# A change to a kernel

A Trainium2 kernel in raw Bass. Each change is traced through the code before it is run; then its result is given, and at the end why.

## The kernel

This version passes the check below. Parts that the changes do not touch are left out, as marked.

~~~python
import concourse.bass as bass
from concourse import mybir
import itertools
from contextlib import ExitStack
F32 = mybir.dt.float32
F32R = mybir.dt.float32r
I32 = mybir.dt.int32
BF16 = mybir.dt.bfloat16
ALU = mybir.AluOpType
ACT = mybir.ActivationFunctionType
AX_X = mybir.AxisListType.X
PE, DVE, ACTE = mybir.EngineType.PE, mybir.EngineType.DVE, mybir.EngineType.Activation
P = 128
class Steps:
    def __init__(self, eng, sem):
        self.eng, self.sem, self.n = eng, sem, 0
    def then(self, ins):
        ins.then_inc(self.sem, 1)
        self.n += 1
        self.eng.wait_ge(self.sem, self.n)
def macaron_kernel(nc, x_in, w_q12, w_k12, w_v, lq1, lk1, lq2, lk2, Wr, br, W1, b1, W2, b2, gamma, beta, out):
    BATCHES, S, D = x_in.shape
    E, F, _ = W1.shape
    TB = S // P
    NT = BATCHES * TB
    N = BATCHES * S
    FC = F // P
    PAIRS = 2 * TB
    GB = BATCHES // 2
    GN = GB * S
    REGION = GN + P
    ROW = D + 1
    GSLOTS = 2 * GN // P + E - 1
    SLOTS = 2 * GSLOTS
    RING = 16
# ... lines 36 to 40 left out
    assert D == P and S == TB * P and F % P == 0 and SLOTS % 2 == 0 and FC % 2 == 0 and TB % QG == 0
    rows = [nc.dram_tensor(f"rows{g}", [E * REGION + P, ROW], F32).ap() for g in range(2)]
# ... lines 43 to 46 left out
    with ctx:
        def sb(name, cols, dt=F32, parts=P):
            return ctx.enter_context(nc.sbuf_tensor(name, [parts, cols], dt))
        def sem(name):
            return ctx.enter_context(nc.semaphore(name))
        banks = ctx.enter_context(nc.psum_tensor("banks", [P, 8 * 512], F32))
        def bank(i, a=0, b=512):
            return banks[:, i * 512 + a:i * 512 + b]
        x = sb("x", NT * D)
        tgt = sb("tgt", NT * D)
        W2_AT, B1_AT, B2_AT = F, F + FC * D, F + FC * D + FC
# ... lines 58 to 64 left out
        ident, ones, upper = sb("ident", P), sb("ones", P), sb("upper", P)
# ... lines 66 to 70 left out
        rowbuf = sb("rowbuf", 2 * TB * 2 * ROW)
        dest = sb("dest", NT * 2, I32)
        G = E * TB
        lg, eq, oh1, oh2, cnt, pos = (sb(n, G) for n in ("lg", "eq", "oh1", "oh2", "cnt", "pos"))
        run = lg
        first, segm = sb("first", G), sb("segm", G)
# ... lines 77 to 90 left out
        idx, ids_f = lent_p(SLOTS, I32), lent_p(GSLOTS)
# ... lines 92 to 100 left out
        block_at = sb("block_at", SLOTS, I32, parts=1)
        row_of = sb("row_of", SLOTS, I32, parts=1)
        padrows = sb("padrows", ROW)
        xn = [sb(f"xn{i}", TB * D) for i in range(2)]
        sum_r = sb("sum_r", TB * D)
        xnTh, xnTl = sb("xnTh", S, F32R), sb("xnTl", S, F32R)
        tgtT = sum_r
        xmh, xml = sb("xmh", 2 * S, F32R), sb("xml", 2 * S, F32R)
        qkw, qkwT = xn[0][:, 0:4 * D], xn[0][:, 4 * D:8 * D]
        scratch = sb("scratch", 13 * S)
        p1 = [scratch[:, i * S:(i + 1) * S] for i in range(3)]
        p2 = [scratch[:, (3 + i) * S:(4 + i) * S] for i in range(2)]
        ATT = 13 * S // 2
        dT = [scratch[:, ATT + i * S:ATT + (i + 1) * S] for i in range(2)]
        osb, osq, xnT = (scratch[:, ATT + i * S:ATT + (i + 1) * S] for i in range(2, 5))
        xnb, vb = xn
        mr = scratch[:, 23 * S // 2:25 * S // 2]
        at = [0]
# ... lines 119 to 126 stand in the diff
        def lent_z(n):
            zat[0] += n
            return zb[0:1, zat[0] - n:zat[0]]
        assert pat[0] <= 2 * TB * 2 * ROW and PAIRS * D * 2 == IP * P
        cmp1, wr, b1r = zb[:, 0:E * GT], zb[0:E, 0:D], zb[0:E * FC, D:2 * D]
        lows = zb[:, :].bitcast(BF16)
# ... lines 133 to 139 stand in the diff
        nb = sb("nb", 2 * TB)
        l1, l2 = sb("l1", TB), sb("l2", TB)
        cc = sb("cc", TB)
        ss, so = sb("ss", TB), sb("so", TB)
        (router_loaded, router_ready, w_loaded, small_loaded, masks_made, pool_step, dve_step, wT_ps, w1_sb, w2_sb, wr_ps,
         lam_in, lam_ps, lam_exp, ln_stats, ln_rstd, rows_ready, rows_copied, tgtT_ps, tgtT_sb, logits_ps, lg_read,
         gap_ready, gap_exp, cnt_ready, prefix_ps, slots_ready, table_ready, pads_sent,
         xT_ps, xT_sb, hT_ps, hT_sb, y_ps, y_sb,
         z_used, xn_ready, xnT_ps, xnTh_sb, xnTl_sb, qkT_ps, qkT_sb, M_ps, M_sb, xm_ps, xmh_sb, xml_sb,
         s_ps, nb_ready, p_ready, diff_ready, dT_ps, dT_sb, xnT_sb, v_ps, v_sb, o_ps, values_added, beta_added,
         ss_ready, so_ready, weighted, scaled, x_done, stored) = (sem(n) for n in (
            "router_loaded", "router_ready", "w_loaded", "small_loaded", "masks_made", "pool_step", "dve_step", "wT_ps",
            "w1_sb", "w2_sb", "wr_ps", "lam_in", "lam_ps", "lam_exp", "ln_stats", "ln_rstd", "rows_ready",
            "rows_copied", "tgtT_ps", "tgtT_sb", "logits_ps", "lg_read", "gap_ready", "gap_exp", "cnt_ready",
            "prefix_ps", "slots_ready", "table_ready", "pads_sent", "xT_ps", "xT_sb",
            "hT_ps", "hT_sb", "y_ps", "y_sb", "z_used", "xn_ready",
            "xnT_ps", "xnTh_sb", "xnTl_sb", "qkT_ps", "qkT_sb", "M_ps", "M_sb", "xm_ps", "xmh_sb", "xml_sb",
            "s_ps", "nb_ready", "p_ready", "diff_ready", "dT_ps", "dT_sb", "xnT_sb", "v_ps", "v_sb", "o_ps",
            "values_added", "beta_added", "ss_ready", "so_ready", "weighted", "scaled", "x_done", "stored"))
        zs_loaded = [sem(f"zs_loaded{b}") for b in range(BATCHES)]
        zs_rest = [sem(f"zs_rest{b}") for b in range(GB, BATCHES)]
        counts_ready = sem("counts_ready")
        x_first, half_stats, half_rstd, half_turned, root_ready = (sem(n) for n in ("x_first", "half_stats", "half_rstd", "half_turned", "root_ready"))
        low_ready, ids_ready, ids_ps, idx_ready = (sem(n) for n in ("low_ready", "ids_ready", "ids_ps", "idx_ready"))
        xrows_sent = [sem(f"xrows_sent{g}") for g in range(2)]
        cc_ready = sem("cc_ready")
        summed, gained, whole = sem("summed"), sem("gained"), sem("whole")
        last_done = sem("last_done")
        hT_first = sem("hT_first")
        x_loaded = [sem(f"x_loaded{b}") for b in range(BATCHES)]
        xt_loaded = [sem(f"xt_loaded{r}") for r in range(RING)]
        rows_sent = [sem(f"rows_sent{par}") for par in range(2)]
        went_by = sem("went_by")
        z_loaded = [sem(f"z_loaded{h}") for h in range(2)]
        z1_loaded = [sem(f"z1_loaded{h}") for h in range(2)]
        came_or_sent = [sem(f"came_or_sent{r}") for r in range(RING)]
        y_written = [sem(f"y_written{r}") for r in range(RING)]
        x_v = x_in.rearrange("b (p j) d -> b p (j d)", p=P)
        out_v = out.rearrange("b (p j) d -> b p (j d)", p=P)
        results_v = results.rearrange("(b p j) d -> b p (j d)", p=P, b=BATCHES)
        row_places = [t.rearrange("p (j k r) -> p j k r", j=TB, k=2)
                      for t in (rowbuf[:, 0:TB * 2 * ROW], rowbuf[:, TB * 2 * ROW:])]
        xrows_v = xrows.rearrange("(p t) d -> p (t d)", p=P)
        def pair_bank(g):
            return 5 if g == 0 else 7
        def routed(a):
            return a - BATCHES + GB
# ... lines 187 to 201 stand in the diff
        rs, nm = ([t[:, i * TB:(i + 1) * TB] for i in range(LN)] for t in (rss, nms))
        blocks_v = blocks[:, :].rearrange("p (e c) -> p e c", e=E)
        dest_v = dest[:, :].rearrange("p (t k) -> p t k", k=2)
        assert BATCHES == 4
        slot_v = slot[:, :].rearrange("p (a j k) -> p a j k", a=BATCHES, k=2)
        xt_v = xt.rearrange("p (r c) -> p r c", r=RING)
        def by_expert(t):
            return t[:, :].rearrange("p (e t) -> p e t", e=E)
        def by_tile(t):
            return t[:, :].rearrange("p (e t) -> p t e", e=E)
        def over_experts(t):
            return t[:, 0:TB].unsqueeze(2).broadcast_to([P, TB, E])
        def over_tiles(t):
            return t[:, :].unsqueeze(2).broadcast_to([P, E, TB])
        def expert_offset(eng, s):
            _, values = nc.values_load_multi_w_load_instructions(
                block_at[0:1, s:s + 1], engines=[eng], min_val=0, max_val=(E - 1) * BLOCK,
                skip_runtime_bounds_check_because="VectorE clamps the table to the last expert")
            return values[0]
        def sent(T, r):
            return 16 * -(-(T - r) // RING)
        def y_gone(T):
            r = T % RING
            return (y_written[r], sent(T, r)) if T - RING < SLOTS else (came_or_sent[r], sent(T, r))
# ... lines 226 to 231 stand in the diff
        GATHER_AT = GSLOTS + 1
        MERGE_AT = GATHER_AT + 9
        WRITTEN_AT = GSLOTS + 3
        MERGING = {0: 2, 1: 1, 2: 2, 3: 1} | {8 + i: 1 + i % 2 for i in range(14)}
        STATS_AT, TURN_AT = 0, 8
        CHOOSE_AT = TURN_AT + 3
        XN_AT = SLOTS - 4
        ROWS_AT = 16
        LAST_AT, LAST_BY = GSLOTS + 9, 9
        def halves_of(tiles):
            return range(tiles * TB // 2, (tiles + 1) * TB // 2)
        def sum_bank(b, h):
            return bank(2 + 2 * (b - GB) + h)
        def out_bank(b, h):
            return bank((0, 1, 6)[2 * (b - GB) + h])
        def choose_tile(b):
            return 0 if b == BATCHES - 1 else 3
        def place_tile(b):
            return 2 if b == BATCHES - 1 else 5
        def wait_apart(eng, *waits):
            for sem, v in waits:
                eng.wait_ge(sem, v)
# ... lines 254 to 256 left out
        def _(sp):
# ... lines 258 to 275 left out
            def pad(g, e):
                at = sp.value_load(carry_i[0:1, g * E + e:g * E + e + 1], min_val=0, max_val=E * REGION)
                sp.dma_start(rows[g][bass.ds(at, P), :], padrows[:, :]).then_inc(pads_sent, 16)
# ... lines 279 to 287 left out
            def load(s):
                T, g = SLOTS + s, s // GSLOTS
                r = T % RING
                at = sp.value_load(row_of[0:1, s:s + 1], min_val=0, max_val=E * REGION)
                wait_apart(sp, (xT_ps, T - RING + 1))
                wait_apart(sp, y_gone(T))
                sp.dma_start(xt[:, r * ROW:(r + 1) * ROW], rows[g][bass.ds(at, P), :]).then_inc(xt_loaded[r], 16)
            def write_y(s):
                r = s % RING
                wait_apart(sp, (y_sb, s + 1))
                sp.dma_start(yrows[s // GSLOTS][s % GSLOTS * P:(s % GSLOTS + 1) * P, :], ys[:, r * D:(r + 1) * D]).then_inc(y_written[r], 16)
            def all_sent(g):
                for r in range(RING):
                    sp.wait_ge(came_or_sent[r], sent(SLOTS + GSLOTS * (g + 1), r))
            for s in range(SLOTS):
# ... lines 303 to 308 left out
            for s in range(SLOTS):
# ... lines 310 to 316 left out
                if s == GSLOTS + RING - 1:
# ... lines 318 to 337 left out
        def _(pool):
            steps = Steps(pool, pool_step)
            pool.memset(ident[:, :], 0.0)
# ... lines 341 to 349 left out
            pool.iota(dest[:, :], [[2 * S, BATCHES], [2, TB], [1, 2]], base=0, channel_multiplier=2 * TB)
            pool.iota(base[:, :], [[REGION, E]], base=0, channel_multiplier=0, allow_small_or_imprecise_dtypes=True)
            pool.iota(first[:, :], [[-1, E], [0, TB]], base=E, channel_multiplier=0, allow_small_or_imprecise_dtypes=True)
            pool.iota(tile128[:, :], [[P, GT]], base=0, channel_multiplier=0, allow_small_or_imprecise_dtypes=True)
            steps.then(pool.iota(sidx[:, :], [[1, GSLOTS]], base=0, channel_multiplier=0, allow_small_or_imprecise_dtypes=True))
            pool.affine_select(out=ident[:, :], in_=ident[:, :], compare_op=ALU.not_equal, fill=1.0, base=0,
# ... lines 356 to 365 left out
            pool.iota(padrows[:, D:ROW].bitcast(I32), [[0, 1]], base=2 * N, channel_multiplier=1)
# ... lines 367 to 377 left out
            def gather_x(T):
                r = T % RING
                if T % GSLOTS == 0:
                    wait_apart(pool, (idx_ready, T // GSLOTS + 1), (xrows_sent[T // GSLOTS], 16 * GB), (wT_ps, 2 * E))
                if T >= RING:
                    wait_apart(pool, (xT_ps, T - RING + 1))
                pool.indirect_dma_start(xt_v[:, r, 0:D], None, xrows, bass.IndirectOffsetOnAxis(idx[:, T:T + 1], 0)).then_inc(came_or_sent[r], 16)
# ... lines 385 to 391 left out
            def gather(b, pieces):
                for i in pieces:
# ... lines 394 to 398 left out
                    if i % TB == 0 and b >= 2:
                        wait_apart(pool, (z_used, 2 * (b - 2) + h + 1))
                    pool.indirect_dma_start(z[:, i * D:(i + 1) * D], None, yrows[b // GB],
                                            bass.IndirectOffsetOnAxis(slot[:, b * PAIRS + i:b * PAIRS + i + 1], 0)).then_inc(loaded, 16)
            def all_written(g):
                for r in range(RING):
                    wait_apart(pool, (y_written[r], sent(GSLOTS * (g + 1), r)))
            def send(s):
                T = SLOTS + s
                r = T % RING
                wait_apart(pool, (y_sb, T + 1))
                pool.indirect_dma_start(results, bass.IndirectOffsetOnAxis(xt_v[:, r, D:ROW].bitcast(I32), 0),
                                        ys[:, r * D:(r + 1) * D], None, bounds_check=2 * N - 1,
# ... lines 412 to 422 left out
            for s in range(WRITTEN_AT):
                wait_apart(pool, (xT_ps, s + 1))
# ... lines 425 to 440 left out
            for T in range(ahead + 8, SLOTS):
# ... lines 442 to 487 left out
            assert n == 4 * BATCHES - 1, n
# ... lines 489 to 492 left out
            for s in range(SLOTS):
# ... lines 494 to 504 left out
        def _(act):
# ... lines 506 to 508 left out
            def weights(experts):
                for g in experts:
                    act.wait_ge(wT_ps, 2 * g + 1)
                    act.activation(blocks_v[:, g, 0:F], bank(g % 2), ACT.Copy).then_inc(w1_sb, 1)
                    act.wait_ge(wT_ps, 2 * g + 2)
                    act.activation(blocks_v[:, g, W2_AT:W2_AT + F], bank(2 + g % 2), ACT.Copy).then_inc(w2_sb, 1)
# ... lines 515 to 533 left out
            def make_xn(b, n, tiles=range(TB)):
                ins = normalise(lambda j: xnb[:, j * D:(j + 1) * D], x[:, b * TB * D:(b + 1) * TB * D], n, tiles)
                if tiles[-1] == TB - 1 or b == 0 and tiles[-1] == TB // 2 - 1:
                    ins.then_inc(xn_ready, 1)
            def copy_rows(b):
                act.wait_ge(rows_ready, 2 * (BATCHES + b + 1))
                rb = rows_of(b)[:, :, 0, 0:D]
                act.activation(rows_of(b)[:, :, 1, 0:D], rb, ACT.Copy)
                act.activation(tgt[:, b * TB * D:(b + 1) * TB * D].rearrange("p (j d) -> p j d", j=TB), rb, ACT.Copy).then_inc(rows_copied, 1)
            def copy_tgtT(a, i):
                act.wait_ge(tgtT_ps, 2 * a + i + 1)
                source = bank(7 if a >= BATCHES else (6, 0)[i])
                act.activation(tgtT[:, i * 512:(i + 1) * 512], source, ACT.Copy).then_inc(tgtT_sb, 2 if a < GB else 1)
            def pair_gap(g):
                act.wait_ge(gap_ready, g + 1)
                act.activation(ex[:, 0:TP], ex[:, 0:TP], ACT.Exp).then_inc(gap_exp, 1)
            def gap(a):
                act.wait_ge(gap_ready, routed(a) + 1)
# ... lines 552 to 580 stand in the diff
            def copy_xm(b):
                for m in range(4):
                    act.wait_ge(xm_ps, 4 * b + m + 1)
                    act.activation(xmh[:, m * 512:(m + 1) * 512], bank(m), ACT.Copy).then_inc(xmh_sb, 1)
            def copy_xnT_whole(b):
                act.wait_ge(xnTl_sb, b + 2)
                act.activation(xnT, banks[:, 4 * 512:6 * 512], ACT.Copy).then_inc(xnT_sb, 1)
            def copy_first_xnT(h):
                c = slice(h * 512, (h + 1) * 512)
                act.wait_ge(xnT_ps, h + 1)
                act.activation(xnTh[:, c], bank(7), ACT.Copy).then_inc(xnTh_sb, 1)
            def copy_first_whole(h):
                act.wait_ge(xnTl_sb, h + 1)
                act.activation(xnT[:, h * 512:(h + 1) * 512], bank(7), ACT.Copy).then_inc(xnT_sb, 1)
            def copy_v(b):
                act.wait_ge(v_ps, b + 1)
                act.activation(vb[:, :], banks[:, 4 * 512:6 * 512], ACT.Copy).then_inc(v_sb, 1)
            def dT_copy(b, i):
# ... lines 599 to 602 left out
                act.activation(dT[t % 2], banks[:, 4 * 512:6 * 512], ACT.Copy).then_inc(dT_sb, 1)
            def take_o(b, i):
# ... lines 605 to 608 left out
                act.activation(osb[:, c], bank(6, 0, D), ACT.Copy)
                act.activation(osq[:, c], bank(6, 0, D), ACT.Square, scale=(OUT_GAIN / D) ** 0.5, accum_out=ss[:, i:i + 1]).then_inc(ss_ready, 1)
            def attention(b, n):
# ... lines 612 to 626 left out
                for i in range(TB):
                    if last and not after and i == 6:
                        copy_tgtT(a, 0)
                    if b == 0 and i == 0:
                        for r in range(RING):
                            act.wait_ge(y_written[r], sent(SLOTS, r))
# ... lines 633 to 687 left out
            def weigh(f, tiles):
# ... lines 689 to 691 left out
                for j in tiles:
                    c = (f * TB + j) * 2
                    ins = act.activation(sums[f][:, j * D:(j + 1) * D], zs[f][:, 2 * j * D:(2 * j + 1) * D], ACT.Copy, scale=wts[:, c:c + 1])
# ... lines 695 to 708 left out
            root(1, (ln_stats, 2))
            copy_tgtT(0, 1)
            for h in range(2):
                first_rows(1, halves_of(h))
            root(2, (ln_stats, 3))
            copy_tgtT(1, 1)
            for h in range(2):
                first_rows(2, halves_of(h))
            root(3, (ln_stats, 4))
            for i in range(2):
                copy_tgtT(2, i)
            for h in range(2):
                first_rows(3, halves_of(h))
            pair_gap(0)
            for i in range(2):
                copy_tgtT(3, i)
            weights(range(E))
            act.wait_ge(lam_ps, 1)
# ... lines 727 to 737 stand in the diff
                    make_xn(0, n, range(j, j + 2))
                if s in (XN_AT, XN_AT + 3):
                    copy_first_xnT((s - XN_AT) // 3)
                if s == XN_AT + 1:
                    copy_first_whole(0)
            copy_xm(0)
            copy_first_whole(1)
            n += 2
# ... lines 746 to 752 stand in the diff
                    make_rows(b, n, range(j, j + 4))
                if s in (TURN_AT, TURN_AT + 1):
                    copy_tgtT(a, s - TURN_AT)
                if s == TURN_AT + 3:
# ... lines 757 to 763 stand in the diff
                    if 0 <= weight < 4:
                        weigh(f, range(2 * weight, 2 * weight + 2))
                    scale = s - LAST_AT - 18 - LAST_BY * f
                    if 0 <= scale < 2:
                        rescale(f, range(4 * scale, 4 * scale + 4))
            def give(b, h):
                i = 2 * (b - GB) + h
                act.wait_ge(whole, i + 1)
                act.activation(x[:, b * TB * D + h * TB * D // 2:][:, 0:TB * D // 2], out_bank(b, h), ACT.Copy).then_inc(x_done, 1)
            weigh(2, halves_of(0))
            weigh(2, halves_of(1))
            weigh(3, halves_of(0))
            rescale(2, halves_of(0))
            weigh(3, halves_of(1))
            rescale(2, halves_of(1))
            give(2, 0)
            rescale(3, halves_of(0))
            give(2, 1)
            give(3, 0)
        @block.tensor
        def _(pe):
# ... lines 785 to 788 left out
            def router_weights():
                pe.wait_ge(masks_made, 1)
                pe.wait_ge(router_loaded, 48)
                pe.transpose(bank(4, 0, E), wr[:, :], ident[0:E, 0:E])
                pe.transpose(bank(4, E, E + E * FC), b1r, ident[0:E * FC, 0:E * FC]).then_inc(wr_ps, 1)
            def weights(experts):
                pe.wait_ge(w_loaded, 32)
                for g in experts:
# ... lines 797 to 799 left out
                    for c in range(FC):
                        k = g * FC + c
                        ins = pe.transpose(bank(g % 2, c * P, (c + 1) * P), raw1[:, k * D:(k + 1) * D], ident[:, :])
                    ins.then_inc(wT_ps, 1)
                    for c in range(FC):
                        k = g * FC + c
                        ins = pe.transpose(bank(2 + g % 2, c * P, (c + 1) * P), raw2[:, k * P:(k + 1) * P], ident[:, :])
                    ins.then_inc(wT_ps, 1)
            def warm(n):
                for _ in range(n):
                    pe.transpose(bank(1, 0, P), ident[:, :], ident[:, :])
            def turn_first_rows(b, i):
                pe.wait_ge(rows_ready, 2 * b + i + 1)
                for j in range(4):
                    c = (b * TB + 4 * i + j) * D
                    ins = pe.transpose(bank((6, 0)[i], j * P, (j + 1) * P), tgt[:, c:c + D], ident[:, :])
# ... lines 816 to 842 left out
            def turn_rows(a, i):
# ... lines 844 to 849 left out
                for j in range(4):
                    ins = pe.transpose(bank(7, j * P, (j + 1) * P), rows_of(a - BATCHES)[:, 4 * i + j, 0, 0:D], ident[:, :])
                ins.then_inc(tgtT_ps, 1)
            def logits(a):
                pe.wait_ge(tgtT_sb, 2 * a + 2)
                pe.wait_ge(slots_ready, routed(a))
                lo = bank(7, 0, G).rearrange("p (e t) -> p e t", e=E)
                for j in range(TB):
                    ins = pe.matmul(lo[:, :, j], tgtT[:, j * P:(j + 1) * P], wrT[:, :], start=True, stop=True)
                ins.then_inc(logits_ps, 1)
            def prefix(a):
                pe.wait_ge(cnt_ready, routed(a) + 1)
                pe.wait_ge(lg_read, routed(a) + 1)
                pe.matmul(bank(7, 0, G), upper[:, :], cnt[:, :], start=True, stop=True)
                pe.matmul(bank(7, G, 2 * G), ones[:, :], cnt[:, :], start=True, stop=True).then_inc(prefix_ps, 1)
            def turn_x(T):
                r = T % RING
                if T < SLOTS:
# ... lines 868 to 876 stand in the diff
                for c in range(FC):
                    ins = pe.matmul(hT_at(T, c), staged(T, c), xT_of(T), start=True, stop=True)
                    if (c + 1) % (FC // 2) == 0:
                        ins.then_inc(hT_ps, 1)
            def second(T, at):
                pe.wait_ge(hT_first, T + 1)
                pe.wait_ge(hT_sb, T + 1)
                if T >= 2:
                    pe.wait_ge(y_sb, T - 1)
                for c in range(FC):
                    ins = pe.matmul(y_at(T), hT_of(T, c), blocks[:, W2_AT + c * D:][:, bass.ds(at, D)], start=(c == 0), stop=(c == FC - 1))
                ins.then_inc(y_ps, 1)
# ... lines 889 to 899 stand in the diff
                pe.wait_ge(xn_ready, b + 2)
                pe.wait_ge(dT_sb, TB * b - 2)
                for t in range(TB):
                    ins = pe.transpose(bank(4 + t // 4, (t % 4) * P, (t % 4 + 1) * P), xnb[:, t * D:(t + 1) * D], ident[:, :])
                ins.then_inc(xnT_ps, 1)
            def turn_first_xn(h):
                pe.wait_ge(xn_ready, h + 1)
                if h:
                    pe.wait_ge(xnT_sb, h)
                for t in range(4):
                    ins = pe.transpose(bank(7, t * P, (t + 1) * P), xnb[:, (4 * h + t) * D:(4 * h + t + 1) * D], ident[:, :])
                ins.then_inc(xnT_ps, 1)
            def multiply_M(b):
                pe.wait_ge(xnTh_sb, b + 2)
                pe.wait_ge(xnTl_sb, b + 2)
# ... lines 915 to 921 stand in the diff
            def scores(b, i):
                for m in range(2):
                    if i:
                        pe.wait_ge(p_ready, 2 * (TB * b + i) + m - 1)
                    for h in range(2):
                        if i == 0:
                            pe.wait_ge(xmh_sb, 4 * b + 2 * m + h + 1)
                            pe.wait_ge(xml_sb, 4 * b + 2 * m + h + 1)
                        c, k = slice(m * S + i * P, m * S + (i + 1) * P), slice(h * 512, (h + 1) * 512)
                        ins = three(bank(2 * m + h), xmh[:, c], xml[:, c], xnTh[:, k], xnTl[:, k])
                    ins.then_inc(s_ps, 1)
            def turn(b, i):
                t = TB * b + i
                pe.wait_ge(diff_ready, t + 1)
                if t:
                    pe.wait_ge(dT_sb, t)
                if i == 0:
                    pe.wait_ge(v_sb, b + 1)
# ... lines 940 to 942 left out
                for k in range(TB):
                    ins = pe.transpose(bank(4 + k // 4, (k % 4) * P, (k % 4 + 1) * P), p1[t % 3][:, k * P:(k + 1) * P], ident[:, :])
# ... lines 945 to 1014 left out
                if b == GB:
                    pair_prefix(0)
            weights(range(E))
            pe.wait_ge(lam_in, 1)
            pe.wait_ge(w2_sb, E)
            pe.matmul(bank(3, 2 * D, 2 * D + 2), ones[:, :], lamp[:, :], start=True, stop=True).then_inc(lam_ps, 1)
            pe.wait_ge(small_loaded, 16 * N_SMALL)
            for m in range(4):
                ins = pe.transpose(bank(4, m * D, (m + 1) * D), qkw[:, m * D:(m + 1) * D], ident[:, :])
            ins.then_inc(qkT_ps, 1)
            find_ids(0, range(4))
            pe.wait_ge(w1_sb, E)
            pe.wait_ge(w2_sb, E)
            pe.wait_ge(qkT_sb, 1)
            pe.wait_ge(lam_exp, 1)
            for m in range(2):
                ins = pe.matmul(bank(3, m * D, (m + 1) * D), qkwT[:, m * D:(m + 1) * D], qkwT[:, (2 + m) * D:(3 + m) * D], start=True, stop=True)
            ins.then_inc(M_ps, 1)
# ... lines 1033 to 1040 stand in the diff
                    pair_prefix(1)
                if LOW_AT < s <= LOW_AT + 4:
                    find_ids(1, range(s - LOW_AT - 1, s - LOW_AT))
                if s in (XN_AT, XN_AT + 3):
                    turn_first_xn((s - XN_AT) // 3)
            multiply_M(0)
            for b in range(BATCHES):
# ... lines 1048 to 1057 stand in the diff
                    logits(a)
                if s == CHOOSE_AT + 3:
                    prefix(a)
            def half_of(t, b, h):
                return t[:, h * TB * D // 2:(h + 1) * TB * D // 2] if b is None else t[:, b * TB * D + h * TB * D // 2:][:, 0:TB * D // 2]
            def half_sum(b, h):
                pe.matmul(sum_bank(b, h), ident[:, :], half_of(tgt, b, h), start=True, stop=False)
                pe.wait_ge(weighted, GB + 2 * (b - GB) + h + 1)
                pe.matmul(sum_bank(b, h), ident[:, :], half_of(sums[b], None, h), start=False, stop=True).then_inc(summed, 1)
            def half_out(b, h):
                pe.matmul(out_bank(b, h), ident[:, :], half_of(x, b, h), start=True, stop=False)
                pe.wait_ge(gained, 2 * (b - GB) + h + 1)
                pe.matmul(out_bank(b, h), ident[:, :], half_of(sums[b], None, h), start=False, stop=True).then_inc(whole, 1)
            pe.wait_ge(y_sb, 2 * SLOTS)
            half_sum(2, 0)
            half_sum(2, 1)
            half_sum(3, 0)
            half_sum(3, 1)
# ... lines 1076 to 1079 left out
        def _(dve):
            steps = Steps(dve, dve_step)
            def router_weights():
                dve.wait_ge(wr_ps, 1)
                dve.tensor_copy(wrT[:, :], bank(4, 0, E))
                dve.tensor_copy(blocks_v[:, :, B1_AT:B2_AT], bank(4, E, E + E * FC).rearrange("p (e c) -> p e c", e=E))
# ... lines 1086 to 1236 left out
            def choose(a):
                dve.wait_ge(lg_read, routed(a) + 1)
                for m, oh in ((m1, oh1), (m2, oh2)):
# ... lines 1240 to 1242 left out
                    steps.then(dve.tensor_tensor(eq[:, :], eq[:, :], first[:, :], ALU.mult))
# ... lines 1244 to 1283 left out
            def table(g):
# ... lines 1285 to 1289 left out
                steps.then(dve.tensor_tensor(c1, carry[:, :].unsqueeze(2).broadcast_to([P, E, GT]),
                                             tile128[:, :].unsqueeze(1).broadcast_to([P, E, GT]), ALU.is_gt))
                steps.then(dve.tensor_reduce(ntile[:, :], c1, AX_X, ALU.add))
                steps.then(dve.tensor_tensor_scan(tend[:, :], onesE[:, :], ntile[0:1, :], 0.0, ALU.mult, ALU.add))
                yield
                c2 = cmp2[:, :].rearrange("p (s e) -> p s e", e=E)
                steps.then(dve.tensor_tensor(c2, sidx[:, :].unsqueeze(2).broadcast_to([1, GSLOTS, E]),
                                             tend[:, :].unsqueeze(1).broadcast_to([1, GSLOTS, E]), ALU.is_ge))
                steps.then(dve.tensor_reduce(eidf[:, :], c2, AX_X, ALU.add))
                yield
                steps.then(dve.tensor_tensor(c2, c2, ntile[0:1, :].unsqueeze(1).broadcast_to([1, GSLOTS, E]), ALU.mult))
                steps.then(dve.tensor_reduce(offf[:, :], c2, AX_X, ALU.add))
                yield
                steps.then(dve.tensor_tensor(offf[:, :], sidx[:, :], offf[:, :], ALU.subtract))
                steps.then(dve.tensor_scalar(offf[:, :], offf[:, :], float(P), None, ALU.mult))
                yield
                steps.then(dve.scalar_tensor_tensor(roff[:, :], eidf[:, :], float(REGION), offf[:, :], ALU.mult, ALU.add))
                dve.tensor_scalar(row_of[:, mine], roff[:, :], float(E * REGION), None, ALU.min)
                steps.then(dve.tensor_scalar(block_at[:, mine], eidf[:, :], float(E - 1), float(BLOCK), ALU.min, ALU.mult))
                dve.tensor_copy(carry[:, :], base[:, :]).then_inc(table_ready, 1)
# ... lines 1310 to 1317 stand in the diff
            def add_b2(T, at):
                r = T % RING
                dve.wait_ge(y_ps, T + 1)
                if T >= RING:
                    dve.wait_ge(*y_gone(T))
                dve.tensor_tensor(ys[:, r * D:(r + 1) * D], y_at(T), blocks[:, B2_AT:][:, bass.ds(at, D)], ALU.add).then_inc(y_sb, 1)
            e_at = {}
            def step(p, s):
# ... lines 1326 to 1335 stand in the diff
            def first_result(b, tiles, z, r):
                for j in tiles:
                    c = (b * TB + j) * D
                    ins = dve.scalar_tensor_tensor(r[:, j * D:(j + 1) * D], z[:, 2 * j * D:(2 * j + 1) * D], w(b, j, 0), tgt[:, c:c + D], ALU.mult, ALU.add)
                return ins
            def second_result(b, tiles, z, r):
                for j in tiles:
                    rj = r[:, j * D:(j + 1) * D]
                    ins = dve.scalar_tensor_tensor(rj, z[:, (2 * j + 1) * D:(2 * j + 2) * D], w(b, j, 1), rj, ALU.mult, ALU.add)
                return ins
            def columns(b, piece, pieces):
                n = TB * D // pieces
                return slice(b * TB * D + piece * n, b * TB * D + (piece + 1) * n)
            def add_beta(p, b):
                dve.wait_ge(rows_ready, 2 * (BATCHES * p + b + 1))
                for q in range(2):
                    xq = x[:, columns(b, q, 2)].rearrange("p (j d) -> p j d", d=D)
                    ins = dve.tensor_tensor(xq, xq, betab[:, :].unsqueeze(1).broadcast_to([P, TB // 2, D]), ALU.add)
# ... lines 1354 to 1369 left out
            def merge_tiles(b, tiles):
# ... lines 1371 to 1373 left out
                second_result(b, tiles, zb, mr).then_inc(z_used, 1)
                dve.wait_ge(z_used, 2 * (b - 1) + h + 1)
# ... lines 1376 to 1407 left out
            def first_merge(n):
                pairs = [range(j, j + 2) for j in range(0, TB, 2)]
                for h in range(2):
# ... lines 1411 to 1415 left out
                    for t in half:
                        ins = second_result(0, t, zb, sum_r)
                        if t is half[-1]:
                            ins.then_inc(z_used, 1)
                            dve.wait_ge(z_used, h + 1)
# ... lines 1421 to 1608 left out
            shifts(3, 5).then_inc(ln_rstd, 1)
            at_once(pair_choose(0))
            at_once(pair_place(0))
            at_once(pair_table(0))
            at_once(pair_ids(0))
            at_once(pair_lows())
            small_weights()
            at_once(pair_weights(0))
            dve.wait_ge(qkT_ps, 1)
            dve.tensor_copy(qkwT[:, :], bank(4)).then_inc(qkT_sb, 1)
            pair_index(0)
            minus_lambda()
            dve.wait_ge(M_ps, 1)
            steps.then(dve.tensor_scalar(Mh[:, :], bank(3, 0, 2 * D), SCALE, None, ALU.mult))
            dve.scalar_tensor_tensor(Ml[:, :], bank(3, 0, 2 * D), SCALE, Mh[:, :].bitcast(F32), ALU.mult, ALU.subtract).then_inc(M_sb, 1)
            n = BATCHES
            first_merging, second_merging = first_merge(n), second_merge(n + 2)
            first_betas = itertools.chain(*(add_beta(0, b) for b in range(BATCHES)))
# ... lines 1627 to 1633 stand in the diff
                if 0 <= s < 3:
                    next(routing)
                    next(routing)
                if PREFIX_AT + 1 <= s < LOW_AT:
                    next(routing, None)
                    if s % 3 == 0:
                        next(routing, None)
                if s == LOW_AT:
                    at_once(routing)
                if LOW_AT <= s < LOW_AT + 4:
                    next(lows_1)
                if s == IDS_AT:
                    pair_index(1)
                if BETA_AT <= s < BETA_AT + 2 * BATCHES:
                    next(first_betas)
                for _ in range(MERGING.get(s - MERGE_AT, 0)):
                    next(first_merging, None)
                if s in (XN_AT + 1, XN_AT + 4):
                    first_xnT_rest((s - XN_AT - 1) // 3)
            at_once(first_merging)
            at_once(itertools.islice(second_merging, 4))
            xm_rest(0)
            n += 3
            for b in range(BATCHES):
                n = attention(b, n)
            a = 2 * BATCHES - 1
            routing = last_route(n)
# ... lines 1661 to 1667 stand in the diff
                if s == TURN_AT + 2:
                    read_logits(a)
                if CHOOSE_AT <= s < CHOOSE_AT + 3:
                    next(choosing, None)
                    next(choosing, None)
                if CHOOSE_AT + 4 <= s < CHOOSE_AT + 7:
                    next(placing, None)
                    next(placing, None)
                if CHOOSE_AT + 7 <= s < CHOOSE_AT + 13:
                    next(tabling, None)
                for f in range(GB):
                    if LAST_AT + 5 + LAST_BY * f <= s < LAST_AT + 16 + LAST_BY * f:
                        next(ending[f], None)
                    if LAST_AT + 20 + LAST_BY * f <= s < LAST_AT + 24 + LAST_BY * f:
                        next(adding[f], None)
                if GSLOTS - 8 <= s < GSLOTS - 8 + 2 * BATCHES:
                    next(last_betas)
            for f in range(GB):
# ... lines 1686 to 1717 left out
~~~

## The check

Each version is built for the chip and then run in the instruction-level simulator with its race detector on. The run must end, and the outputs must be finite and agree with the reference within bounds. A version can fail by a data race, a semaphore race, a deadlock, NaN or inf, wrong values, a read of memory that it has not written, or a refusal by the build. The simulator fills memory that was never written with NaN and refuses most reads of bytes that still belong to an earlier tile.

## Change 1, to the kernel above

~~~diff
--- before.py
+++ after.py
@@ -119,8 +119,8 @@
         def lent(n):
             at[0] += n
             return scratch[:, at[0] - n:at[0]]
-        xt, xT, w1s, hT, ys = lent(RING * ROW), lent(2 * P), lent(2 * F), lent(2 * F), lent(RING * D)
-        assert at[0] <= ATT
+        xt, xT, w1s, hT, ys = lent(RING * ROW), lent(3 * P), lent(3 * F), lent(3 * F), lent(RING * D)
+        assert at[0] <= ATT + S
         raw1, raw2 = scratch[:, 0:E * F], scratch[:, E * F:2 * E * F]
         zb = sb("zb", PAIRS * D)
         zat = [0]
@@ -133,7 +133,7 @@
         z1 = scratch[:, ATT + 2 * S:ATT + 2 * S + PAIRS * D]
         zat[0] = E * GT
         cmp2 = lent_z(GSLOTS * E)
-        assert at[0] <= ATT
+        assert at[0] <= ATT + S
         eidf, offf, roff = lent_z(GSLOTS), lent_z(GSLOTS), lent_z(GSLOTS)
         zs = [zb, xmh[:, :].bitcast(F32), xml[:, :].bitcast(F32), scratch[:, 0:PAIRS * D]]
         sums = [sum_r, xn[0], xn[1], scratch[:, 12 * S:13 * S]]
@@ -187,15 +187,17 @@
         def low_at(i):
             return lows[:, i * P:(i + 1) * P]
         def xT_of(T):
-            return xT[:, T % 2 * P:(T % 2 + 1) * P]
+            return xT[:, T % 3 * P:(T % 3 + 1) * P]
+        def turned_x(T):
+            return bank(0, T % 2 * P, (T % 2 + 1) * P)
         def staged(T, c, n=1):
-            return w1s[:, T % 2 * F + c * P:T % 2 * F + (c + n) * P]
+            return w1s[:, T % 3 * F + c * P:T % 3 * F + (c + n) * P]
         def hT_at(T, c):
-            return bank(2 + 2 * (T % 2) + 2 * c // FC, c % (FC // 2) * P, (c % (FC // 2) + 1) * P)
+            return bank(((4, 5), (6, 1), (2, 3))[T % 3][2 * c // FC], c % (FC // 2) * P, (c % (FC // 2) + 1) * P)
         def hT_of(T, c):
-            return hT[:, (T % 2 * FC + c) * P:(T % 2 * FC + c + 1) * P]
+            return hT[:, (T % 3 * FC + c) * P:(T % 3 * FC + c + 1) * P]
         def y_at(T):
-            return bank((6, 1)[T % 2], 0, D)
+            return bank(0, (2 + T % 2) * P, (2 + T % 2) * P + D)
         def rows_of(b):
             return row_places[b % 2]
         mv = [mvs[:, i * 2 * TB:(i + 1) * 2 * TB].rearrange("p (j c) -> p j c", c=2) for i in range(LN)]
@@ -226,6 +228,7 @@
         N_SMALL = 10
         GROUPS = TB // QG
         Y_BEHIND, Y_NEAR = 12, 7
+        H_LEAD, X_LEAD = 2, 4
         BETA_AT = 18
         X_AHEAD, X_MOST = 5, 14
         PREFIX_AT, LOW_AT, IDS_AT = 4, 18, 23
@@ -552,29 +555,29 @@
                 act.activation(ex[:, 0:TB], ex[:, 0:TB], ACT.Exp).then_inc(gap_exp, 1)
             def copy_xT(T):
                 act.wait_ge(xT_ps, T + 1)
-                if T >= 2:
-                    act.wait_ge(hT_ps, 2 * T - 2)
-                act.activation(xT_of(T), bank(0, 0, P), ACT.Copy).then_inc(xT_sb, 1)
+                if T >= 3:
+                    act.wait_ge(hT_ps, 2 * T - 4)
+                act.activation(xT_of(T), turned_x(T), ACT.Copy).then_inc(xT_sb, 1)
             def stage_w1(T, at):
-                if T >= 2:
-                    act.wait_ge(hT_ps, 2 * T - 2)
+                if T >= 3:
+                    act.wait_ge(hT_ps, 2 * T - 4)
                 act.activation(staged(T, 0, FC), blocks[:, bass.ds(at, F)], ACT.Copy).then_inc(w1_sb, 1)
             def relu_first(T, at):
                 act.wait_ge(hT_ps, 2 * T + 1)
-                if T >= 2:
-                    act.wait_ge(y_ps, T - 1)
+                if T >= 3:
+                    act.wait_ge(y_ps, T - 2)
                 for c in range(FC // 2):
                     ins = act.activation(hT_of(T, c), hT_at(T, c), ACT.Relu, bias=blocks[:, B1_AT + c:][:, bass.ds(at, 1)], scale=1.0)
                 ins.then_inc(hT_first, 1)
             e_at = {}
             def step(p, s):
                 t = SLOTS * p + s
-                if s + 2 < SLOTS:
-                    e_at[s + 2] = expert_offset(ACTE, s + 2)
-                    copy_xT(t + 2)
-                    stage_w1(t + 2, e_at[s + 2])
-                if 0 <= s + 1 < SLOTS:
-                    relu_first(t + 1, e_at.pop(s + 1))
+                if s + X_LEAD < SLOTS:
+                    e_at[s + X_LEAD] = expert_offset(ACTE, s + X_LEAD)
+                    copy_xT(t + X_LEAD)
+                    stage_w1(t + X_LEAD, e_at[s + X_LEAD])
+                if 0 <= s + H_LEAD < SLOTS:
+                    relu_first(t + H_LEAD, e_at.pop(s + H_LEAD))
             def copy_xnT(b):
                 act.wait_ge(xnT_ps, b + 2)
                 act.activation(xnTh[:, :], banks[:, 4 * 512:6 * 512], ACT.Copy).then_inc(xnTh_sb, 1)
@@ -727,11 +730,11 @@
             act.activation(lame[:, :], bank(3, 2 * D, 2 * D + 2), ACT.Exp).then_inc(lam_exp, 1)
             n = BATCHES + 1
             act.wait_ge(table_ready, 1)
-            for s in range(-2, SLOTS):
+            for s in range(-X_LEAD, SLOTS):
                 step(0, s)
                 if s == PREFIX_AT + 1:
                     pair_gap(1)
-                if s == GSLOTS - 3:
+                if s == GSLOTS - X_LEAD - 1:
                     act.wait_ge(table_ready, 2)
                 if MERGE_AT + 23 <= s < MERGE_AT + 27:
                     j = 2 * (s - MERGE_AT - 23)
@@ -746,7 +749,7 @@
             for b in range(BATCHES):
                 n = attention(b, n)
             b, a = BATCHES - 1, 2 * BATCHES - 1
-            for s in range(-2, SLOTS):
+            for s in range(-X_LEAD, SLOTS):
                 step(1, s)
                 if s in (STATS_AT + 5, STATS_AT + 6):
                     j = 4 * (s - STATS_AT - 5)
@@ -757,7 +760,7 @@
                     copy_rows(b)
                 if s == CHOOSE_AT + 3:
                     gap(a)
-                if s == GSLOTS - 3:
+                if s == GSLOTS - X_LEAD - 1:
                     act.wait_ge(table_ready, 4)
                 for f in range(GB):
                     weight = s - LAST_AT - 4 * f
@@ -868,9 +871,9 @@
                     pe.wait_ge(came_or_sent[r], sent(T + 1, r))
                 else:
                     pe.wait_ge(xt_loaded[r], sent(T + 1, r) - sent(SLOTS, r))
-                if T:
-                    pe.wait_ge(xT_sb, T)
-                pe.transpose(bank(0, 0, P), xt_v[:, r, 0:D], ident[:, :]).then_inc(xT_ps, 1)
+                if T >= 2:
+                    pe.wait_ge(xT_sb, T - 1)
+                pe.transpose(turned_x(T), xt_v[:, r, 0:D], ident[:, :]).then_inc(xT_ps, 1)
             def first(T):
                 pe.wait_ge(xT_sb, T + 1)
                 pe.wait_ge(w1_sb, E + T + 1)
@@ -889,11 +892,11 @@
             w_at = {}
             def step(p, s):
                 t = SLOTS * p + s
-                if s + 2 < SLOTS:
-                    turn_x(t + 2)
-                    w_at[s + 2] = expert_offset(PE, s + 2)
-                if 0 <= s + 1 < SLOTS:
-                    first(t + 1)
+                if 0 <= s + H_LEAD < SLOTS:
+                    w_at[s + H_LEAD] = expert_offset(PE, s + H_LEAD)
+                    first(t + H_LEAD)
+                if s + X_LEAD < SLOTS:
+                    turn_x(t + X_LEAD)
                 if s >= 0:
                     second(t, w_at.pop(s))
             def turn_xn(b):
@@ -915,7 +918,7 @@
                 for m in range(4):
                     if b:
                         pe.wait_ge(p_ready, 2 * TB * b - 1 + m // 2)
-                    elif m == 1:
+                    elif m == 0:
                         pe.wait_ge(y_sb, SLOTS)
                     c, h = slice((m // 2) * D, (m // 2 + 1) * D), slice((m % 2) * 512, (m % 2 + 1) * 512)
                     three(bank(m), Mh[:, c], Ml[:, c], xnTh[:, h], xnTl[:, h]).then_inc(xm_ps, 1)
@@ -1033,8 +1036,8 @@
             pe.wait_ge(M_sb, 1)
             pe.wait_ge(idx_ready, 1)
             pe.wait_ge(table_ready, 1)
-            for s in range(-2, SLOTS):
-                if s == GSLOTS - 2:
+            for s in range(-X_LEAD, SLOTS):
+                if s == GSLOTS - H_LEAD:
                     pe.wait_ge(table_ready, 2)
                 step(0, s)
                 if s == PREFIX_AT:
@@ -1048,10 +1051,10 @@
                 attention(b)
             a = 2 * BATCHES - 1
             pe.wait_ge(table_ready, 3)
-            for s in range(-2, SLOTS):
+            for s in range(-X_LEAD, SLOTS):
                 if s in (TURN_AT, TURN_AT + 1):
                     turn_rows(a, s - TURN_AT)
-                if s == GSLOTS - 2:
+                if s == GSLOTS - H_LEAD:
                     pe.wait_ge(table_ready, 4)
                 step(1, s)
                 if s == TURN_AT + 2:
@@ -1310,8 +1313,8 @@
                 yield
             def relu_rest(T, at):
                 dve.wait_ge(hT_ps, 2 * T + 2)
-                if T >= 2:
-                    dve.wait_ge(y_ps, T - 1)
+                if T >= 3:
+                    dve.wait_ge(y_ps, T - 2)
                 for c in range(FC // 2, FC):
                     ins = dve.tensor_scalar(hT_of(T, c), hT_at(T, c), blocks[:, B1_AT + c:][:, bass.ds(at, 1)], 0.0, ALU.add, ALU.max)
                 ins.then_inc(hT_sb, 1)
@@ -1326,10 +1329,10 @@
                 t = SLOTS * p + s
                 if s >= 1:
                     add_b2(t - 1, e_at.pop(s - 1))
-                if s + 2 < SLOTS:
-                    e_at[s + 2] = expert_offset(DVE, s + 2)
-                if 0 <= s + 1 < SLOTS:
-                    relu_rest(t + 1, e_at[s + 1])
+                if s + H_LEAD + 1 < SLOTS:
+                    e_at[s + H_LEAD + 1] = expert_offset(DVE, s + H_LEAD + 1)
+                if 0 <= s + H_LEAD < SLOTS:
+                    relu_rest(t + H_LEAD, e_at[s + H_LEAD])
             def w(b, j, k):
                 c = (b * TB + j) * 2 + k
                 return wts[:, c:c + 1]
@@ -1627,7 +1630,7 @@
             last_betas = itertools.chain(*(add_beta(1, b) for b in range(BATCHES)))
             routing = itertools.chain(pair_choose(1), pair_place(1), pair_table(1), pair_ids(1), pair_weights(1))
             lows_1 = pair_lows()
-            for s in range(-2, SLOTS + 1):
+            for s in range(-H_LEAD - 1, SLOTS + 1):
                 step(0, s)
                 if s == -1:
                     read_pair(1)
@@ -1661,7 +1664,7 @@
             choosing, placing, tabling = choose(a), place(a, BATCHES - 1), table(1)
             ending = [last_sums(b, n + 1 + b) for b in range(GB)]
             adding = [last_add(b) for b in range(GB)]
-            for s in range(-2, SLOTS + 1):
+            for s in range(-H_LEAD - 1, SLOTS + 1):
                 step(1, s)
                 if s >= STATS_AT:
                     next(routing, None)
~~~

### Trace

1. Hunks in order.
- `lent`: `xT`, `w1s`, `hT` grow from 2 to 3 slots in `scratch`; both asserts are relaxed to `ATT + S`.
- `xT_of`, `staged`, `hT_of` index by `T % 3`. New `turned_x(T)` is bank 0, columns `T % 2 * P`. `hT_at` uses bank pairs (4,5), (6,1), (2,3). `y_at` moves from banks 6/1 to bank 0, columns `(2 + T % 2) * P`.
- New constants `H_LEAD, X_LEAD = 2, 4`.
- ScalarE: `copy_xT` and `stage_w1` wait `hT_ps >= 2T-4`; `relu_first` waits `y_ps >= T-2`; `step` leads become 4 and 2.
- ScalarE loops start at -4; the `table_ready` waits move to `GSLOTS - 5`.
- TensorE: `turn_x` waits `xT_sb >= T-1` and writes `turned_x(T)`; `step` issues `first(t+2)`, `turn_x(t+4)`, `second(t)`.
- `multiply_M` waits `y_sb >= SLOTS` at `m == 0`.
- TensorE loops start at -4; the `table_ready` waits are at `GSLOTS - H_LEAD`.
- VectorE: `relu_rest` waits `y_ps >= T-2`; offsets load 3 ahead; loops start at -3.

2. Bank 0, first trips, the transposes against their reader. With P = D = 128, `turned_x(0)` is columns 0-127 and `turned_x(1)` is columns 128-255 of bank 0, on all 128 partitions.
- TensorE s=-4: `turn_x(0)` writes columns 0-127 and raises `xT_ps` to 1.
- TensorE s=-3: `turn_x(1)` waits only on `came_or_sent[1]`, since `if T >= 2:` is false. It writes columns 128-255.
- ScalarE s=-4: `copy_xT(0)` waits `xT_ps >= 1` and reads columns 0-127.

Does anything keep `turn_x(1)` apart from `copy_xT(0)`? The old line `if T: pe.wait_ge(xT_sb, T)` did: `turn_x(1)` needed `xT_sb >= 1`. It is replaced by a wait one trip weaker. TensorE executes no other wait between the two transposes. `copy_xT(0)` waits for 1, not 2. So a TensorE write and a ScalarE read on bank 0 are unordered. The Trainium skill, "PSUM — Partial Sum Buffer", states that two engines on one bank and quadrant at once collide even at disjoint columns, and that PSUM is to be guarded by bank, not by address.

3. Middle trip, s=10, p=0. TensorE issues `first(12)`, `turn_x(14)`, `second(10)`.
- `turn_x(14)` waits `xT_sb >= 13`, so `copy_xT(12)` is done and columns 0-127 are free by address. `first(12)` needs the same count.
- `copy_xT(13)` reads columns 128-255 at ScalarE s=9, after `xT_ps >= 14` and `hT_ps >= 22`. Nothing makes `turn_x(14)` wait for `xT_sb >= 14`. The conflict of step 2 repeats on most trips.
- `second(10)` writes `y_at(10)`, bank 0 columns 256-383, after `y_sb >= 9`, which is `add_b2(8)`. `add_b2(9)` on VectorE reads columns 384-511 after `y_ps >= 10` and is not waited for. TensorE write against VectorE read, one bank, unordered. Before the change these were banks 6 and 1.
- `copy_xT(14)` on ScalarE waits `xT_ps >= 15` and can read bank 0 while `second(10)` writes it and while `add_b2(9)` reads it. The same page counts a read against a read by two engines as a collision.

Last trip of a pass: at s = SLOTS-1 `step` issues only `second`, still unordered with `add_b2(t-1)` in bank 0.

4. Accumulation in bank 0. `second` opens with `start=(c == 0)` and its FC matmuls are issued in one run; `turn_x` comes before the group, not inside it. Matmuls start and complete in program order, by the same page. A transpose or a later `start=True` clears bits of the bank, not data, so the finished `y_at(T-1)` stays readable. The sums survive.

5. hT banks. T=0 uses (4,5), T=1 uses (6,1), T=2 uses (2,3), T=3 returns to (4,5). Does `first(3)` wait for the relus of T=0? It is issued at s=1, after `second(0)` at s=0, which waited `hT_first >= 1` and `hT_sb >= 1`. In general `first(t+2)` follows `second(t-1)`, whose waits cover T-3. Closed. `relu_first` reads the first bank of a pair after `hT_ps >= 2T+1`, while TensorE writes the second bank; `relu_rest` reads the second after `2T+2`.

6. New first users of banks 4, 6, 1. Bank 4 was read by `tensor_copy(qkwT, bank(4))`, covered by `pe.wait_ge(qkT_sb, 1)`. Banks 0 to 3 from `weights` are covered by `w1_sb >= E` and `w2_sb >= E`; bank 3 by `M_sb`. `pair_prefix(1)` and `find_ids(1, ...)` run inside the loop, with `pair_bank(0)` = 5 and `pair_bank(1)` = 7; their bodies are left out, so any use of bank 5 cannot be traced.

7. SBUF slots by 3.
- `copy_xT(T)` and `stage_w1(T)` overwrite slot `T % 3`, last read by `first(T-3)`, which brings `hT_ps` to 2(T-3)+2 = 2T-4. For T=3 the wait is 2, the end of `first(0)`. Correct.
- `relu_first(T)` and `relu_rest(T)` overwrite `hT` slot `T % 3`, read by `second(T-3)`, which brings `y_ps` to T-2. For T=3 that is 1. Correct.

8. Progress. ScalarE s=-1: `copy_xT(3)` needs `xT_ps >= 4` (TensorE s=-1) and `hT_ps >= 2` (s=-2). TensorE s=-1: `first(1)` needs `xT_sb >= 2` from ScalarE s=-3; `turn_x(3)` needs the same. TensorE s=0: `second(0)` needs `relu_first(0)` at ScalarE s=-2, behind `copy_xT(2)`, which needs `turn_x(2)` at TensorE s=-2. All point backward. At s=1, `relu_first(3)` needs `y_ps >= 1` from TensorE s=0. No cycle among the printed lines. The gather look-ahead on GpSimd is partly left out.

9. Offsets. ScalarE loads index s+4 from s=-4 and pops at s+2; it first loads index GSLOTS at s = GSLOTS-4, after the wait placed at the end of s = GSLOTS-5. TensorE loads GSLOTS at s = GSLOTS-2, after its wait at that trip. VectorE loads GSLOTS at s = GSLOTS-3, and it writes `block_at` itself; `pair_table(1)` is forced by `at_once(routing)` at s=18. Whether GSLOTS-3 exceeds 18, and the timing in the second pass, depend on shapes not given. VectorE s=-3 loads index 0 and `add_b2(t-1, ...)` is guarded by `s >= 1`.

10. Scratch. `at[0]` may now pass `ATT` by up to S, into `dT[0]`; `ys` is the last piece. `xnT` and `osb` start at `ATT + 2S` or later and are untouched. In attention for b=0, i=0, ScalarE waits on every `y_written[r]` before its `dT_copy` calls in that loop, which orders the stores out of `ys` first. The size of `scratch` is unchanged. F and S are not given, so the assert cannot be summed; with `hT_at` needing only FC/2·P ≤ 512 columns per bank, the printed lines show no refusal.

11. `multiply_M(0)` writes bank 0 at m=0 after `y_sb >= SLOTS`, so the last `add_b2` has read it; banks 1 to 3 were read by relus that precede that count.

12. Weighing. Slot waits, counts and issue order hold, and no deadlock shows. The fault is bank 0: `turn_x(1)` against `copy_xT(0)` is unordered on every schedule and is met at the first two trips, before any possible fault from steps 6, 9 or 10. The `y_at` placement adds TensorE, ScalarE and VectorE conflicts on later trips. The forecast is a data race as a PSUM bank conflict.

Verdict before the run: it fails with a data race (chance of passing: 7 in 100).

### Result

The version failed with a data race.

~~~text
PsumBankConflict: PSUM bank conflict (core 0): PE WRITE(banks) and the earlier Activation READ(banks) both use PSUM bank 0, partitions 0-31, and nothing orders them: the earlier instruction is Activation instruction #66 and engine PE is only synchronized with Activation instructions through #65.
Prior Instruction I-3849 : ACT Activation wait:S[xT_ps]>=1 out=[dt.float32@scratch_set+2064:[[13312, 128], [1, 128]]] in=[dt.float32@banks_set:[[4096, 128], [1, 128]], 0, 1, 0] func=ActivationFunctionType.Copy  update:S[xT_sb]++1
Current Instruction I-9183 :  PE Matmult wait:S[came_or_sent1]>=16 out=[dt.float32@banks_set+128:[[4096, 128], [1, 128]]] in=[dt.float32@ident_set:[[128, 128], [1, 128]], dt.float32@scratch_set+129:[[13312, 128], [1, 128]]] start_tensor_calc=True stop_tensor_calc=True is_transpose=True tile_size=(128, 128) tile_position=(0, 0)  update:S[xT_ps]++1
~~~

## Trying a fix

Step 2 found it: PE `turn_x(1)`, bank 0 from column 128, against Activation `copy_xT(0)`, columns 0-127. Step 3's `y_at` conflicts share bank 0. Repair needs separate banks: one for x, two for y, four for `hT_at`, with an earlier relu wait in `first`.

~~~diff
--- before.py
+++ after.py
@@ -190,13 +190,13 @@
             return xT[:, T % 3 * P:(T % 3 + 1) * P]
         def turned_x(T):
-            return bank(0, T % 2 * P, (T % 2 + 1) * P)
+            return bank(0, 0, P)
         def staged(T, c, n=1):
             return w1s[:, T % 3 * F + c * P:T % 3 * F + (c + n) * P]
         def hT_at(T, c):
-            return bank(((4, 5), (6, 1), (2, 3))[T % 3][2 * c // FC], c % (FC // 2) * P, (c % (FC // 2) + 1) * P)
+            return bank(2 + 2 * (T % 2) + 2 * c // FC, c % (FC // 2) * P, (c % (FC // 2) + 1) * P)
         def hT_of(T, c):
             return hT[:, (T % 3 * FC + c) * P:(T % 3 * FC + c + 1) * P]
         def y_at(T):
-            return bank(0, (2 + T % 2) * P, (2 + T % 2) * P + D)
+            return bank((6, 1)[T % 2], 0, D)
         def rows_of(b):
             return row_places[b % 2]
@@ -872,8 +872,11 @@
                 else:
                     pe.wait_ge(xt_loaded[r], sent(T + 1, r) - sent(SLOTS, r))
-                if T >= 2:
-                    pe.wait_ge(xT_sb, T - 1)
+                if T:
+                    pe.wait_ge(xT_sb, T)
                 pe.transpose(turned_x(T), xt_v[:, r, 0:D], ident[:, :]).then_inc(xT_ps, 1)
             def first(T):
+                if T >= 2:
+                    pe.wait_ge(hT_first, T - 1)
+                    pe.wait_ge(hT_sb, T - 1)
                 pe.wait_ge(xT_sb, T + 1)
                 pe.wait_ge(w1_sb, E + T + 1)
~~~

`turn_x(T)` follows `copy_xT(T-1)`; y alternates between banks 6 and 1; `first(T)` follows both relus of T-2. Those relus sit two trips back on ScalarE and VectorE, so no cycle appears. The leads and the three SBUF slots stay. The remaining risk is what bank 0 hid: the scratch overlap of `ys` with `dT[0]`, and the left-out gather and load loops under the longer lead. The printed orderings favour a pass. Chance of passing: 77 in 100.

The patched version passed the check.

The check found no unordered access and no wrong value in the patched version, which was not run on a chip. It cures the fault by real order and by separate banks: each transpose again follows the previous copy, `y_at` leaves bank 0 for banks 6 and 1, and `first(T)` follows both relus of T-2 before it reuses their banks. The repair did not need separate banks as such: accesses that share a bank are also safe when waits order them. It gives up the second x tile and third `hT_at` pair in PSUM, keeping both leads and the three SBUF slots. The `m == 0` wait in `multiply_M` could return to `m == 1`; no run tested that.

## Why change 1 failed

The deciding rule comes from the Trainium skill, "PSUM — Partial Sum Buffer": two engines on one bank and quadrant must be ordered, even at disjoint columns. Before the change, `if T: pe.wait_ge(xT_sb, T)` made each transpose follow the previous copy, and `y_at` alternated between banks 6 and 1, away from the transposes in bank 0.

A chip would be harmed where the accesses overlap: that page reports status 1004 and mostly wrong data for colliding readers.

The trace in hindsight. Step 2 decided it. Steps 9 and 10 were wrong to call the shapes not given. The copy of `bank(g % 2)` into `blocks_v[:, g, 0:F]` fixes F = 512, the copy of `banks[:, 4 * 512:6 * 512]` into `xnTh[:, :]` fixes S = 1024, and `assert BATCHES == 4` is printed. So `at[0]` is 2064 + 384 + 1536 + 1536 + 2048 = 7568 against `ATT + S` = 7680, and GSLOTS-3 is 28 + E, above 18.

The conflicts of step 3 on `y_at` were never reported, because the run stopped first; the patched version removes them. It keeps the leads, the three SBUF slots and the scratch layout, so its pass supports steps 7 to 10 where they argued that counts, progress and the `ys` overlap hold. Step 6 rested on left-out lines for the use of bank 5 in the loop, and step 10 on the left-out body of `attention` for the order of `dT_copy` after the `y_written` waits. Step 9 left the timing of `table` on VectorE in the second pass open; the patched version keeps those leads and no fault showed there.

To carry over. When a change moves PSUM tiles into a shared bank or weakens a wait on one, check every pair of accesses by two different engines to the same bank and quadrant, reads against reads included, also on the trips where a guard skips the wait. Disjoint columns give no protection.
